# A change to a kernel

A Trainium2 kernel in raw Bass. Each change is traced through the code before it is run; then its result is given, and at the end why.

## The inputs

From the reference program:

~~~python
kernel_name = 'mk_flamingo_gated_d4_seqx_r8_5355d6'
~~~

The reference program's inputs, by name, type and shape:

~~~text
x: float32 [2, 256, 512]
ctx_4096: float32 [2, 512, 512]
g_xattn: float32 [4]
g_ffn: float32 [4]
L0_xattn_Wq: float32 [512, 4096]
L0_xattn_Wk: float32 [512, 512]
L0_xattn_Wv: float32 [512, 512]
L0_xattn_Wo: float32 [4096, 512]
L0_ffn_W_org: float32 [512, 512]
L0_ffn_lora_down: float32 [8, 512, 64]
L0_ffn_lora_up: float32 [8, 64, 512]
L0_ffn_lora_keys: float32 [8, 128]
L0_ffn_Wq: float32 [128, 512]
L1_xattn_Wq: float32 [1536, 512]
L1_xattn_Wk: float32 [384, 512]
L1_xattn_Wv: float32 [384, 512]
L1_xattn_Wo: float32 [512, 1536]
L1_ffn_route_w: float32 [8, 512]
L1_ffn_A: float32 [8, 16, 512]
L1_ffn_Bw: float32 [8, 512, 16]
L2_xattn_Wq: float32 [512, 512]
L2_xattn_Wk: float32 [512, 128]
L2_xattn_Wv: float32 [512, 128]
L2_xattn_Wo: float32 [512, 512]
L2_ffn_gate_w: float32 [1376, 512]
L2_ffn_up_w: float32 [1376, 512]
L2_ffn_down_w: float32 [512, 1376]
L2_ffn_gate_a: float32 [16, 512]
L2_ffn_gate_b: float32 [1376, 16]
L2_ffn_up_a: float32 [16, 512]
L2_ffn_up_b: float32 [1376, 16]
L2_ffn_down_a: float32 [16, 1376]
L2_ffn_down_b: float32 [512, 16]
L3_xattn_x1_scale: float32 [1]
L3_xattn_x1_zp: float32 [1]
L3_xattn_x2_scale: float32 [1]
L3_xattn_x2_zp: float32 [1]
L3_ffn_w_gate: float32 [1376, 512]
L3_ffn_w_up: float32 [1376, 512]
L3_ffn_w_down: float32 [512, 1376]
~~~

## The kernel

This version passes the check below. Parts that the changes do not touch are left out, as marked.

~~~python
from contextlib import ExitStack
import concourse.bass as bass
from concourse import mybir
ALU = mybir.AluOpType
ACT = mybir.ActivationFunctionType
AX = mybir.AxisListType
F32 = mybir.dt.float32
# ... lines 8 to 13 stand in the diff
B = 2
ROWS = 512
RT = ROWS // P
CTX = 512
S = CTX + ROWS // B
VT = S // P
HI, LO = 0, 1
PAIRS = ((HI, HI), (HI, LO), (LO, HI))
FH = 1376
FT = -(-FH // P)
FPAD = FT * P
QCH = 3 * FT
MXB = 32
NQ = D // MXB
RNE = 1.5 * 2.0 ** 23
# ... lines 29 to 31 left out
class Count:
    def __init__(self, sem):
        self.sem, self.n, self.it, self.per = sem, 0, None, 0
    def enter(self, it, per):
        self.it, self.per, self.base, self.n = it, per, self.n, 0
    def leave(self, trips):
        assert self.n == self.per, (self.sem, self.n, self.per)
        self.n, self.it = self.base + trips * self.per, None
    def at(self, n):
        return n if self.it is None else self.it * self.per + (self.base + n)
    def inc(self, instruction):
        instruction.then_inc(self.sem, 1)
        self.n += 1
        return self.n
    def wait(self, engine, n=None):
        engine.wait_ge(self.sem, self.at(self.n if n is None else n))
# ... lines 48 to 54 left out
        inner, last = {}, {}
# ... lines 56 to 64 left out
        self.place = {j: i + 1 for i, j in enumerate(order)}
# ... lines 66 to 82 left out
A0 = Attention("l0", 32, 4, 128)
A1 = Attention("l1", 16, 4, 96)
TAIL_BANKS = (7, 3, 4, 5)
AHEAD = 3
def build(nc, t, out):
    with ExitStack() as ctx:
        sems = {}
        def sem(name):
            if name not in sems:
                sems[name] = ctx.enter_context(nc.semaphore(name))
            return sems[name]
        def sb(name, shape, dt=F32, scope=ctx):
            return scope.enter_context(nc.sbuf_tensor(name, shape, dt))
        ps = ctx.enter_context(nc.psum_tensor("ps", [P, 8, 512], F32))
        w3gu = nc.dram_tensor("w3gu", (2, FPAD, D), BF16, kind="Internal").ap()
        w3d = nc.dram_tensor("w3d", (D, FPAD), BF16, kind="Internal").ap()
        def bank(b, n=512, p=P):
            return ps[0:p, b, 0:n]
        ident = sb("ident", [P, P])
        x = sb("x", [P, RT, D])
        xn = sb("xn", [P, RT, D])
# ... lines 104 to 106 left out
        stat = sb("stat", [P, RT, 6])
        mv = sb("mv", [P, RT, 2])
        vare = sb("vare", [P, RT])
        rstd = sb("rstd", [P, RT])
        neghalf = sb("neghalf", [P, RT])
        one = sb("one", [P, 1])
        dve_seq = Count(sem("dve_seq"))
# ... lines 114 to 142 left out
        with ExitStack() as grp:
            sb("kept", [P, 10, 512], F32, grp)
            worg = sb("worg", [P, KT, D], F32, grp)
            down = sb("down", [P, KT, D], F32, grp)
# ... lines 147 to 157 left out
        with ExitStack() as grp:
            wa = sb("wa", [P, KT, 136], F32, grp)
            wb = sb("wb", [P, D], F32, grp)
            top = sb("top", [P, RT, 1], F32, grp)
# ... lines 162 to 189 left out
        f2gb = sb("f2gb", [32, FT, 2, P])
        f2a_raw = sb("f2a_raw", [P, KT, 32])
        wguT = sb("wguT", [P, 2, KT, FPAD], BF16)
        wdT = sb("wdT", [P, FT, D], BF16)
        identb = sb("identb", [P, P], BF16)
        amax = sb("amax", [P, 64])
        minv = sb("minv", [P, 64])
        mscale = sb("mscale", [P, 3, 64], BF16)
# ... lines 198 to 203 stand in the diff
        rowc = sb("rowc", [P, RT])
        with ExitStack() as grp:
# ... lines 206 to 213 left out
            fh = sb("fh", [P, D], F32, grp)
            f2h = sb("f2h", [P, 2, 2, D], F32R, grp)
# ... lines 216 to 229 stand in the diff
        def layer_done(v, counter, value):
            v.wait_ge(counter, value)
            v.sem_inc(sem("layer_done"), 1)
# ... lines 233 to 243 stand in the diff
            for r in range(RT):
# ... lines 245 to 259 stand in the diff
            for r in range(RT):
                if u == 0 and r == 0:
                    pe.wait_ge(sem("const"), 4)
                pe.wait_ge(sem("rows_ready"), RT * u + r + 1)
                for k in range(KT):
                    last = nc.tensor.transpose(ps[:, first + r, k * P:(k + 1) * P], xn[:, r, k * P:(k + 1) * P], ident[:])
                last.then_inc(sem("turned"), 1)
        def turn_act(a, u, plain=False):
            for r in range(RT):
                a.wait_ge(sem("turned"), RT * u + r + 1)
                to = (xTf if plain else xT[:, HI])[:, :, r * P:(r + 1) * P]
                nc.scalar.activation(to, bank(TURN_BANK.get(u, 0) + r).rearrange("p (k c) -> p k c", k=KT),
                                     ACT.Copy).then_inc(sem("xT_hi"), 1)
        def turn_dve(v, u):
            for r in range(RT):
                v.wait_ge(sem("xT_hi"), RT * u + r + 1)
                nc.vector.tensor_tensor(xT[:, LO, :, r * P:(r + 1) * P],
                                        bank(TURN_BANK.get(u, 0) + r).rearrange("p (k c) -> p k c", k=KT),
                                        xT[:, HI, :, r * P:(r + 1) * P].bitcast(F32),
                                        ALU.subtract).then_inc(sem("xT_lo"), 1)
        EXP = 0x7F800000
        def blocks(ap):
            return ap.rearrange("p (b c) -> p b c", c=MXB)
        def per_block(ap):
            return ap.unsqueeze(2).to_broadcast([ap.shape[0], ap.shape[1], MXB])
# ... lines 285 to 291 left out
        def at(it, A, name, n):
            before = A0.kv * att_per(A0)["raw" if name.startswith("raw") else name] if A is A1 else 0
            return it * att_per(A)[name] + (before + n + (name in credit))
# ... lines 295 to 298 left out
        def att_total(A):
            return at(A.kv - 1, A, "w", A.jobs)
        def over_heads(engine, A, stream, between=None):
# ... lines 302 to 308 left out
        def att_sp(sp, A):
# ... lines 310 to 314 left out
            def store_weights(it, u):
                sp.wait_ge(sem("w3_done"), A.tile(it, u) * 4 + 8)
                sp.sem_inc(sem("w3_turn"), 1)
                gate_up = w3gu.rearrange("w (f p) n -> p f w n", p=P)
                down = w3d.rearrange("(k p) (f c) -> p f k c", p=P, c=P)
# ... lines 320 to 349 left out
        def att_pool(g, A, layer_norm):
# ... lines 351 to 367 left out
            def split(it, entries):
                for j in entries:
                    w, h = A.stream[j]
                    if w in "kv":
                        dst, src = wkv[:, j, :, 0:KT * A.hd], raw[:, j % 2, 0:KT * A.hd]
                        g.wait_ge(s["kv_full"], at(it, A, "kv_full", 0))
                    elif w == "q":
                        dst, src = wq[:, h % 2, :, 0:KT * A.hd], raw[:, j % 2, 0:KT * A.hd]
                        g.wait_ge(s["w_full"], at(it, A, "w_full", A.place["Q", h - 2, 0] if h >= 2 else 0))
                    else:
                        dst, src = wo[0:A.hd, h % 2], raw[0:A.hd, j % 2, :]
# ... lines 379 to 437 left out
                def wait(name, n):
                    pe.wait_ge(s[name], at(it, A, name, n))
# ... lines 440 to 506 left out
        def kv_dst(A, part, c):
# ... lines 508 to 512 left out
            src = bank(4 + c - 3, 4 * hd).rearrange("p (j d) -> p j d", j=4)
# ... lines 514 to 518 left out
        def att_act(a, A, gate):
            s = {n: sem(f"att_{n}") for n in att_per(A)}
            hd = A.hd
            def keys_or_values(it, c, full):
                a.wait_ge(s["kv_full"], at(it, A, "kv_full", full))
                to, src = kv_dst(A, HI, c)
# ... lines 525 to 538 left out
                def wait(name, n):
                    a.wait_ge(s[name], at(it, A, name, n))
# ... lines 541 to 575 left out
        def att_dve(v, A):
            s = {n: sem(f"att_{n}") for n in att_per(A)}
            hd = A.hd
            def keys_or_values(it, c, his):
                v.wait_ge(s["kv_hi"], at(it, A, "kv_hi", his))
                to, src = kv_dst(A, LO, c)
# ... lines 582 to 625 left out
            def head(it, ahead):
                def wait(name, n):
                    v.wait_ge(s[name], at(it, A, name, n))
                for n, inner, job in A.steps:
# ... lines 630 to 639 left out
                    if 2 <= n < A.items + 2:
# ... lines 641 to 643 left out
                        nc.vector.tensor_tensor(to, ps[:, 4:6, 0:S // 2].rearrange("p a (j c) -> p a j c", j=3),
                                                hi, ALU.subtract).then_inc(s["pT"], 1)
                    if n >= 5 and n % 2 == 1:
# ... lines 647 to 649 left out
                        nc.vector.tensor_tensor(oT[0:hd, h % 2, LO, b * 256:(b + 1) * 256], bank(6, 256, hd),
                                                oT[0:hd, h % 2, HI, b * 256:(b + 1) * 256].bitcast(F32),
                                                ALU.subtract).then_inc(s["oT"], 1)
# ... lines 653 to 659 left out
                    if job:
                        work(it, job)
                    if ahead and A.items <= n < A.items + 3:
# ... lines 663 to 668 stand in the diff
                keys_or_values(0, c, c + 1)
# ... lines 670 to 673 left out
        def mlp0_sp(sp):
            sp.wait_ge(sem("layer_done"), 1)
            for dst, name in ((down, "f0_down"), (worg, "f0_worg"), (up, "f0_up"), (fwq, "f0_wq")):
                sp.dma_start(dst[:], t[name].rearrange("(k p) n -> p k n", p=P)).then_inc(sem(name), 16)
# ... lines 678 to 736 left out
        def mlp0_dve(v):
            v.wait_ge(sem("xT_hi"), RT * 2)
            nc.vector.tensor_reduce(msum[:], xTf[:].rearrange("p k (b n) -> p k b n", b=B), AX.X,
                                    ALU.add).then_inc(sem("f0_msum"), 1)
# ... lines 741 to 746 left out
            nc.vector.tensor_scalar(coef[:], soft[:, 0:8], soft[:, 10:11], None, ALU.mult).then_inc(sem("f0_coef"), 1)
# ... lines 748 to 753 left out
            for k in range(KT):
                v.wait_ge(sem("f0_h"), k + 1)
                for b in range(B):
                    nc.vector.tensor_scalar(hT[:, k, b * 256:(b + 1) * 256], ps[:, k, b * 256:(b + 1) * 256],
                                            spread[:, k, b:b + 1], None, ALU.mult).then_inc(sem("f0_hT"), 1)
# ... lines 759 to 765 stand in the diff
            sp.dma_start(wb[:], t["f1_b"]).then_inc(sem("f1_b"), 16)
# ... lines 767 to 783 left out
        def mlp1_act(a):
            a.wait_ge(sem("f1_turned"), 1)
            nc.scalar.activation(whT[:], bank(0), ACT.Copy).then_inc(sem("f1_whT"), 1)
        def mlp1_dve(v):
# ... lines 788 to 803 left out
            dve_seq.inc(nc.vector.tensor_tensor(hit[:], hit[:], top[:].to_broadcast([P, RT, 8]), ALU.mult))
            dve_seq.wait(v)
            for r in range(RT):
                nc.vector.tensor_tensor(wh[:, r, :].rearrange("p (e n) -> p e n", e=8),
                                        ps[:, 4 + r, 0:P].rearrange("p (e n) -> p e n", e=8),
                                        hit[:, r, :].unsqueeze(2).to_broadcast([P, 8, 16]),
                                        ALU.mult).then_inc(sem("f1_wh"), 1)
# ... lines 811 to 817 stand in the diff
                sp.dma_start(dst[:], t[name].rearrange("(k p) n -> p k n", p=P)).then_inc(sem(name), 16)
        def att2_pool(g):
            g.wait_ge(sem("layer_done"), 4)
# ... lines 821 to 864 left out
        def att2_pe(pe):
# ... lines 866 to 930 left out
            def rows(g, before, n):
# ... lines 932 to 1010 left out
                    a.wait_ge(sem("layer_done"), 4)
# ... lines 1012 to 1074 left out
        def att2_dve(v):
# ... lines 1076 to 1089 left out
            def rows(g):
# ... lines 1091 to 1094 left out
                nc.vector.tensor_tensor(
# ... lines 1096 to 1098 left out
                    ALU.mult).then_inc(sem("l2_rows"), 1)
# ... lines 1100 to 1102 left out
            for n in range(STEPS2):
# ... lines 1104 to 1107 left out
                if i == 2 and g:
                    rows(g - 1)
            rows(G2 - 1)
            v.wait_ge(sem("l2_rows"), G2)
            v.sem_inc(sem("rows_ready"), RT)
        def att2_out_dve(v):
# ... lines 1114 to 1122 stand in the diff
            step(nc.vector.tensor_reduce(amax[:, 0:nb], blocks(src), AX.X, ALU.max, apply_absolute_value=True))
            step(nc.vector.tensor_scalar(amax[:, 0:nb], amax[:, 0:nb], 2.0 ** -100, None, ALU.max))
            dve_seq.inc(nc.vector.tensor_scalar(minv[:, 0:nb].bitcast(U32), amax[:, 0:nb].bitcast(U32), EXP, EXP,
# ... lines 1126 to 1146 stand in the diff
            for j in range(3):
                sp.dma_start(f2raw[:, j], t["f2_w"][j]).then_inc(sem(f"f2_raw{j}"), 16)
            sp.dma_start(f2gb[:], t["f2_gb"].rearrange("j r (w n) -> r j w n", w=2)).then_inc(sem("f2_gb"), 16)
            sp.dma_start(f2a_raw[:], t["f2_a"].rearrange("(k p) n -> p k n", p=P)).then_inc(sem("f2_a"), 16)
        def mlp2_sp(sp):
            sp.wait_ge(sem("layer_done"), 5)
            sp.dma_start(f2db[:], t["f2_db"]).then_inc(sem("f2_db"), 16)
            sp.dma_start(sz[:], t["l3_sz"].partition_broadcast(P)).then_inc(sem("l3_sz"), 16)
            sp.dma_start(ctxn[:], t["ctx"].rearrange("(c p) n -> p c n", p=P)).then_inc(sem("l3_ctx"), 16)
            sp.wait_ge(sem("w3_stored"), 32 * FT + 32)
            for j in range(3, FT):
# ... lines 1158 to 1160 left out
                if j in (4, 5):
                    sp.dma_start_transpose(wguT[:, j - 4], w3gu[j - 4]).then_inc(sem("m3_wT"), 16)
                if j == 6:
                    sp.dma_start_transpose(wdT[:], w3d).then_inc(sem("m3_wT"), 16)
        def f2_loads(j):
            return j // 3 * 16 + 16
        def f2_split_lo(g, part, n):
            lo, hi = W_COLS[part]
            g.wait_ge(sem(f"f2_{part}_hi"), n + 1)
            nc.gpsimd.tensor_tensor(f2w[:, n % 2, LO, lo:hi], f2raw[:, n % 3, lo:hi],
                                    f2w[:, n % 2, HI, lo:hi].bitcast(F32), ALU.subtract).then_inc(
# ... lines 1172 to 1176 left out
        def mlp2_pool(g):
            g.wait_ge(sem("layer_done"), 5)
            nc.gpsimd.memset(identb[:], 0.0).then_inc(sem("constb"), 1)
            nc.gpsimd.memset(onesb[:], 1.0).then_inc(sem("constb"), 1)
            g.wait_ge(sem("constb"), 2)
            nc.gpsimd.affine_select(out=identb[:], in_=identb[:], compare_op=ALU.not_equal, fill=1.0, base=0,
                                    pattern=[[-1, P]], channel_multiplier=1).then_inc(sem("constb"), 1)
# ... lines 1184 to 1189 stand in the diff
            for r in range(RT):
                nc.tensor.matmul(bank(r), zeros[:, 0:P], zeros[:], start=True, stop=False)
# ... lines 1192 to 1198 left out
            def gate_up(j):
                pe.wait_ge(sem("f2_wg"), j + 1)
                for w in range(2):
                    if j:
                        pe.wait_ge(sem(("f2_g", "f2_h")[w]), j)
                    for k in range(KT):
                        for wp, xp in PAIRS:
                            nc.tensor.matmul(bank(4 + w), f2w[:, j % 2, wp, w * D + k * P:w * D + (k + 1) * P],
                                             xT[:, xp, k, :], start=(k == 0 and (wp, xp) == PAIRS[0]), stop=False)
                    if j == 0 and w == 0:
                        pe.wait_ge(sem("f2_aT"), 1)
                        pe.wait_ge(sem("f2_gb"), 16)
                    nc.tensor.matmul(bank(4 + w), f2gb[:, j, w, :], f2aT[:],
                                     start=False, stop=True).then_inc(sem(("f2_gate", "f2_up")[w]), 1)
            def down_tile(j):
# ... lines 1214 to 1219 left out
                for wp, hp in PAIRS:
                    last = nc.tensor.matmul(bank(6, 512, 16), f2w[:, j % 2, wp, 3 * D:3 * D + 16],
                                            f2h[:, j % 2, hp, :], start=False,
                                            stop=(j == FT - 1 and (wp, hp) == PAIRS[-1]))
                last.then_inc(sem("f2_down"), 1)
            gate_up(0)
# ... lines 1226 to 1232 stand in the diff
                nc.tensor.matmul(bank(r), f2daT[:, r * P:(r + 1) * P], f2db[:], start=False,
                                 stop=True).then_inc(sem("f2_out"), 1)
        def f2_split_hi(a, part, n):
# ... lines 1236 to 1242 left out
            nc.scalar.activation(f2w[:, n % 2, HI, lo:hi], f2raw[:, n % 3, lo:hi],
                                 ACT.Copy).then_inc(sem(f"f2_{part}_hi"), 1)
# ... lines 1245 to 1249 left out
        def mlp2_act(a):
            a.wait_ge(sem("f2_a"), 16)
            a.wait_ge(sem("layer_done"), 5)
            nc.scalar.activation(f2a[:, HI], f2a_raw[:], ACT.Copy).then_inc(sem("f2_a_hi"), 1)
        def mlp2_loop_act(a):
            a.wait_ge(sem("f2_aT_full"), 1)
            nc.scalar.activation(f2aT[:], bank(7, 512, 32), ACT.Copy).then_inc(sem("f2_aT"), 1)
            def exps(j):
                a.wait_ge(sem("f2_gate"), j + 1)
                nc.scalar.activation(fe[:], bank(4), ACT.Tanh, scale=0.5).then_inc(sem("f2_e"), 1)
            exps(0)
            for j in range(FT):
# ... lines 1262 to 1264 left out
                nc.scalar.activation(f2h[:, j % 2, HI], fh[:], ACT.Copy).then_inc(sem("f2_hi"), 1)
# ... lines 1266 to 1271 left out
            a.wait_ge(sem("f2_down"), FT)
            nc.scalar.activation(f2daT[:], bank(6, 512, 16), ACT.Copy).then_inc(sem("f2_daT"), 1)
        def mlp2_split_dve(v):
            v.wait_ge(sem("f2_a_hi"), 1)
            nc.vector.memset(zeros[:].bitcast(F32), 0.0)
            nc.vector.tensor_tensor(f2a[:, LO], f2a_raw[:], f2a[:, HI].bitcast(F32),
                                    ALU.subtract).then_inc(sem("f2_a_split"), 1)
        def consts3_dve(v):
            v.wait_ge(sem("l3_sz"), 16)
            two = sz[:].rearrange("p (a b) -> p a b", b=2)
            dve_seq.inc(nc.vector.reciprocal(inv[:], two[:, :, 0]))
            dve_seq.inc(nc.vector.tensor_scalar(zc[:, 0:2], two[:, :, 1], -1.0, 128.0, ALU.mult, ALU.add))
            dve_seq.inc(nc.vector.tensor_tensor(zc[:, 2:3], sz[:, 0:1], sz[:, 2:3], ALU.mult))
            dve_seq.wait(v)
# ... lines 1286 to 1291 stand in the diff
                dve_seq.inc(nc.vector.tensor_scalar(ctxn[:], ctxn[:], inv[:, 1:2], sz[:, 3:4], ALU.mult, ALU.add))
            if stage == 1:
                dve_seq.wait(v)
                dve_seq.inc(nc.vector.tensor_scalar(ctxn[:], ctxn[:], 0.0, 255.0, ALU.max, ALU.min))
            if stage == 2:
                dve_seq.wait(v)
                nc.vector.tensor_scalar(q2b[:], ctxn[:], RNE, RNE + 128.0, ALU.add, ALU.subtract).then_inc(
                    sem("l3_qctx"), 1)
        def mlp2_dve(v):
            for j in range(FT):
                v.wait_ge(sem("f2_e"), j + 1)
                nc.vector.scalar_tensor_tensor(fs[:], fe[:], 1.0, bank(4), ALU.add,
                                               ALU.mult).then_inc(sem("f2_g"), 1)
                v.wait_ge(sem("f2_g"), j + 1)
                v.wait_ge(sem("f2_up"), j + 1)
                nc.vector.scalar_tensor_tensor(fh[:], fs[:], 0.5, bank(5), ALU.mult,
                                               ALU.mult).then_inc(sem("f2_h"), 1)
                v.wait_ge(sem("f2_hi"), j + 1)
                nc.vector.tensor_tensor(f2h[:, j % 2, LO], fh[:], f2h[:, j % 2, HI].bitcast(F32),
# ... lines 1311 to 1400 stand in the diff
                for j in range(FT):
                    last = nc.tensor.transpose(ps[:, 6 + j // 8, :].bitcast(BF16)[:, (j % 8) * P:(j % 8 + 1) * P],
                                               hq[:, r % 2, j * P:(j + 1) * P], identb[:])
                last.then_inc(sem("m3_hturned"), 1)
                pe.wait_ge(sem("m3_hT"), 2 * r + 2)
# ... lines 1406 to 1444 stand in the diff
                                               ALU.mult).then_inc(sem("m3_g"), 1)
                v.wait_ge(sem("m3_g"), r + 1)
                v.wait_ge(sem("m3_up"), r + 1)
                nc.vector.scalar_tensor_tensor(mh[:], me[:], 0.5, flat(3), ALU.mult,
# ... lines 1449 to 1479 stand in the diff
            sp.dma_start(ctxraw[:, :, 0:CTX], context[:, :, 0:CTX]).then_inc(sem("ctx_loaded0"), 16)
            sp.dma_start(x[:], t["x"].rearrange("(r p) d -> p r d", p=P)).then_inc(sem("x_loaded"), 16)
            sp.dma_start(ctxraw[:, :, CTX:B * CTX], context[:, :, CTX:B * CTX]).then_inc(sem("ctx_loaded1"), 16)
            sp.dma_start(gates[:], t["gates"].partition_broadcast(P)).then_inc(sem("gates_loaded"), 16)
            att_sp(sp, A0)
            mlp0_sp(sp)
            att_sp(sp, A1)
            mlp1_sp(sp)
# ... lines 1488 to 1496 stand in the diff
            nc.gpsimd.memset(neghalf[:], -0.5).then_inc(sem("const"), 1)
            nc.gpsimd.memset(one[:], 1.0).then_inc(sem("const"), 1)
            g.wait_ge(sem("const"), 3)
# ... lines 1500 to 1506 stand in the diff
            mlp0_pool(g)
            att_pool(g, A1, lambda: ln_pool(g, 2))
            ln_pool(g, 3)
            att2_weights_pool(g)
            ln_pool(g, 4)
            att2_pool(g)
            att2_keys_pool(g)
            mlp2_early_pool(g)
            ln_pool(g, 5)
# ... lines 1516 to 1522 stand in the diff
            turn_pe(pe, 1)
            mlp0_pe(pe)
            att_pe(pe, A1, 2)
# ... lines 1526 to 1537 left out
        def _(a):
            for b in range(B):
                a.wait_ge(sem(f"ctx_loaded{b}"), 16)
                nc.scalar.activation(ctxT[:, HI, :, b * CTX:(b + 1) * CTX], ctxraw[:, :, b * CTX:(b + 1) * CTX],
                                     ACT.Copy).then_inc(sem("ctx_hi"), 1)
# ... lines 1543 to 1556 left out
            mlp2_early_act(a)
            turn_act(a, 5, plain=True)
# ... lines 1559 to 1566 stand in the diff
            def split_context(b):
                cols = slice(b * CTX, (b + 1) * CTX)
                v.wait_ge(sem("ctx_hi"), b + 1)
                nc.vector.tensor_tensor(ctxT[:, LO, :, cols], ctxraw[:, :, cols], ctxT[:, HI, :, cols].bitcast(F32),
# ... lines 1571 to 1605 stand in the diff
        d = w.shape[1] // n
        return w.reshape(KT, P, n, d).transpose(2, 1, 0, 3).reshape(n, P, KT * d)
    a = {k: np.asarray(v) for k, v in i.items()}
    def pad(w):
        z = np.zeros(w.shape[:-1] + (FPAD,), w.dtype)
# ... lines 1611 to 1614 left out
    def rows(w):
# ... lines 1616 to 1668 left out
~~~

## The check

Each version is built for the chip and then run in the instruction-level simulator with its race detector on. The run must end, and the outputs must be finite and agree with the reference within bounds. A version can fail by a data race, a semaphore race, a deadlock, NaN or inf, wrong values, a read of memory that it has not written, or a refusal by the build. The simulator fills memory that was never written with NaN and refuses most reads of bytes that still belong to an earlier tile.

## Change 1, to the kernel above

~~~diff
--- before.py
+++ after.py
@@ -8,6 +8,7 @@
 F32R = mybir.dt.float32r
 BF16 = mybir.dt.bfloat16
 U32 = mybir.dt.uint32
+F8 = mybir.dt.float8e4
 P = 128
 D = 512
 KT = D // P
@@ -198,6 +199,7 @@
         sz = sb("sz", [P, 4])
         inv = sb("inv", [P, 2])
         zc = sb("zc", [P, 4])
+        zs = sb("zs", [P, 4])
         q2b = sb("q2b", [P, 2 * KT, D], BF16)
         q1b = sb("q1b", [P, RT, D], BF16)
         onesb = sb("onesb", [P, P], BF16)
@@ -216,14 +218,11 @@
         with ExitStack() as grp:
             q1T = sb("q1T", [P, KT, ROWS], BF16, grp)
             colc = sb("colc", [P, B, D], F32, grp)
-            lin = sb("lin", [P, D], F32, grp)
             xqT = sb("xqT", [P, KT, ROWS], BF16, grp)
             me = sb("me", [P, FPAD], F32, grp)
             mh = sb("mh", [P, FPAD], F32, grp)
-            mx2_a = sb("mx2_a", [P, 2, FPAD], F32, grp)
-            mx2_t = sb("mx2_t", [P, 2, FPAD], F32, grp)
-            mx3_a = sb("mx3_a", [P, D], F32, grp)
-            mx3_t = sb("mx3_t", [P, D], F32, grp)
+            h8 = sb("h8", [P, FPAD], F8, grp)
+            x8 = sb("x8", [P, D], F8, grp)
             hq = sb("hq", [P, 2, FPAD], BF16, grp)
             hqT = sb("hqT", [P, FT, P], BF16, grp)
         block = ctx.enter_context(nc.Block())
@@ -233,11 +232,8 @@
         def add_to_x(r, b, gate, counter):
             nc.vector.scalar_tensor_tensor(x[:, r, :], bank(b), tg[:, gate:gate + 1], x[:, r, :],
                                            ALU.mult, ALU.add).then_inc(counter, 1)
-        def ln_dve(v, s):
-            if s == 0:
-                v.wait_ge(sem("x_loaded"), 16)
-            else:
-                v.wait_ge(sem("layer_done"), s)
+        def ln_first_dve(v):
+            v.wait_ge(sem("x_loaded"), 16)
             for r in range(RT):
                 dve_seq.inc(nc.vector.bn_stats(stat[:, r, :], x[:, r, :]))
             dve_seq.wait(v)
@@ -245,15 +241,39 @@
                 dve_seq.inc(nc.vector.bn_aggr(mv[:, r, :], stat[:, r, :]))
             dve_seq.wait(v)
             nc.vector.tensor_scalar(vare[:], mv[:, :, 1], 1e-5, None, ALU.add).then_inc(sem("ln_var"), 1)
-            v.wait_ge(sem("ln_rstd"), s + 1)
+            v.wait_ge(sem("ln_rstd"), 1)
             for r in range(RT):
                 nc.vector.tensor_scalar(xn[:, r, :], x[:, r, :], mv[:, r, 0:1], rstd[:, r:r + 1],
                                         ALU.subtract, ALU.mult).then_inc(sem("rows_ready"), 1)
+        def ln_row(s, r):
+            return 1 + RT * (s - 1) + r + 1
+        def ln_row_variance(v, s, r, counter, value):
+            v.wait_ge(counter, value)
+            dve_seq.inc(nc.vector.bn_stats(stat[:, r, :], x[:, r, :]))
+            dve_seq.wait(v)
+            dve_seq.inc(nc.vector.bn_aggr(mv[:, r, :], stat[:, r, :]))
+            dve_seq.wait(v)
+            nc.vector.tensor_scalar(vare[:, r:r + 1], mv[:, r, 1:2], 1e-5, None, ALU.add).then_inc(sem("ln_var"), 1)
+        def ln_row_out(v, s, r):
+            v.wait_ge(sem("ln_rstd"), ln_row(s, r))
+            nc.vector.tensor_scalar(xn[:, r, :], x[:, r, :], mv[:, r, 0:1], rstd[:, r:r + 1],
+                                    ALU.subtract, ALU.mult).then_inc(sem("rows_ready"), 1)
+        def ln_row_dve(v, s, r, counter, value):
+            ln_row_variance(v, s, r, counter, value)
+            if r:
+                ln_row_out(v, s, r - 1)
+            if r == RT - 1:
+                layer_done(v, counter, value)
+                ln_row_out(v, s, r)
+        def ln_first_pool(g):
+            g.wait_ge(sem("ln_var"), 1)
+            g.wait_ge(sem("const"), 4)
+            nc.gpsimd.tensor_tensor(rstd[:], vare[:], neghalf[:], ALU.pow).then_inc(sem("ln_rstd"), 1)
         def ln_pool(g, s):
-            g.wait_ge(sem("ln_var"), s + 1)
-            if s == 0:
-                g.wait_ge(sem("const"), 4)
-            nc.gpsimd.tensor_tensor(rstd[:], vare[:], neghalf[:], ALU.pow).then_inc(sem("ln_rstd"), 1)
+            for r in range(RT):
+                g.wait_ge(sem("ln_var"), ln_row(s, r))
+                nc.gpsimd.tensor_tensor(rstd[:, r:r + 1], vare[:, r:r + 1], neghalf[:, r:r + 1],
+                                        ALU.pow).then_inc(sem("ln_rstd"), 1)
         TURN_BANK = {0: 4, 2: 4, 4: 4}
         def turn_pe(pe, u):
             first = TURN_BANK.get(u, 0)
@@ -663,6 +683,8 @@
                         keys_or_values(it + 1, n - A.items, n - A.items + 1)
                 for job in A.tail:
                     work(it, job, TAIL_BANKS[job[2]])
+                    if not ahead:
+                        ln_row_dve(v, 1 if A is A0 else 3, job[2], s["w"], at(it, A, "w", A.place[job]))
                 if ahead:
                     values(it + 1)
             for c in range(3):
@@ -759,7 +781,7 @@
             for r in range(RT):
                 v.wait_ge(sem("f0_out"), r + 1)
                 add_to_x(r, 4 + r, 1, sem("added"))
-            layer_done(v, sem("added"), 1 * RT)
+                ln_row_dve(v, 2, r, sem("added"), 0 * RT + r + 1)
         def mlp1_sp(sp):
             sp.wait_ge(sem("layer_done"), 3)
             sp.dma_start(wa[:], t["f1_a"].rearrange("(k p) n -> p k n", p=P)).then_inc(sem("f1_a"), 16)
@@ -811,7 +833,7 @@
             for r in range(RT):
                 v.wait_ge(sem("f1_out"), r + 1)
                 add_to_x(r, 4 + r, 3, sem("added"))
-            layer_done(v, sem("added"), 2 * RT)
+                ln_row_dve(v, 4, r, sem("added"), 1 * RT + r + 1)
         def att2_sp(sp):
             sp.wait_ge(sem("layer_done"), 3)
             for dst, name in ((l2wkv_raw, "l2_wkv"), (l2wq_raw, "l2_wq"), (l2wo, "l2_wo")):
@@ -1114,9 +1136,11 @@
             for r in range(RT):
                 v.wait_ge(sem("l2_out"), r + 1)
                 add_to_x(r, 4 + r, 4, sem("added"))
-            layer_done(v, sem("added"), 3 * RT)
-        def mx_scale(v, src, mbits, y, a, slot=0):
+                ln_row_dve(v, 5, r, sem("added"), 2 * RT + r + 1)
+        SHIFT = 6
+        def mx_fp6(v, out, src, q8, slot):
             nb = src.shape[1] // MXB
+            top = 7.5 * 2.0 ** -SHIFT
             def step(ins):
                 dve_seq.inc(ins)
                 dve_seq.wait(v)
@@ -1126,21 +1150,12 @@
                                                 ALU.bitwise_and, ALU.bitwise_xor))
             step(nc.vector.tensor_scalar(amax[:, 0:nb].bitcast(U32), amax[:, 0:nb].bitcast(U32), EXP, None,
                                          ALU.bitwise_and))
-            dve_seq.inc(nc.vector.tensor_scalar(mscale[:, slot, 0:nb], amax[:, 0:nb], 0.25, None, ALU.mult))
-            step(nc.vector.scalar_tensor_tensor(blocks(y), blocks(src), 2.0, per_block(minv[:, 0:nb]), ALU.mult,
+            dve_seq.inc(nc.vector.tensor_scalar(mscale[:, slot, 0:nb], amax[:, 0:nb], 0.25 * 2.0 ** SHIFT, None,
                                                 ALU.mult))
-            step(nc.vector.tensor_scalar(a.bitcast(U32), y.bitcast(U32), EXP, None, ALU.bitwise_and))
-            return nc.vector.tensor_scalar(a, a, 1.0, RNE * 2.0 ** -mbits, ALU.max, ALU.mult)
-        def mx_round(engine, q, y, a, seq, waits):
-            seq.inc(engine.tensor_tensor(y, y, a, ALU.add))
-            seq.wait(waits)
-            return engine.tensor_tensor(q, y, a, ALU.subtract)
-        def mx_finish(v, q, mbits, slot=0):
-            top = (2.0 - 2.0 ** -mbits) * 4.0
-            dve_seq.inc(nc.vector.tensor_scalar(q, q, top, -top, ALU.min, ALU.max))
-            dve_seq.wait(v)
-            return nc.vector.tensor_tensor(blocks(q), blocks(q), per_block(mscale[:, slot, 0:q.shape[1] // MXB]),
-                                           ALU.mult)
+            step(nc.vector.scalar_tensor_tensor(blocks(q8), blocks(src), 2.0 ** (1 - SHIFT), per_block(minv[:, 0:nb]),
+                                                ALU.mult, ALU.mult, saturate=False))
+            step(nc.vector.tensor_scalar(q8, q8, top, -top, ALU.min, ALU.max, saturate=False))
+            return nc.vector.tensor_tensor(blocks(out), blocks(q8), per_block(mscale[:, slot, 0:nb]), ALU.mult)
         W_COLS = {"wg": (0, 2 * D), "wd": (2 * D, 3 * D + 16)}
         def mlp2_early_sp(sp):
             sp.wait_ge(sem("l2_kv_full"), 4)
@@ -1184,6 +1199,14 @@
             for n in range(2, FT):
                 f2_split_lo(g, "wg", n)
                 f2_split_lo(g, "wd", n)
+        col_banks = (7, 4)
+        def att3_columns_pe(pe, b):
+            pe.wait_ge(sem("l3_qctx"), 1)
+            pe.wait_ge(sem("f2_aT"), 1)
+            for k in range(KT):
+                last = nc.tensor.matmul(bank(col_banks[b]), onesb[:], q2b[:, KT * b + k, :], start=(k == 0),
+                                        stop=(k == KT - 1))
+            last.then_inc(sem("l3_col"), 1)
         def mlp2_pe(pe):
             pe.wait_ge(sem("f2_a_split"), 1)
             pe.wait_ge(sem("xT_lo"), 4 * RT)
@@ -1226,7 +1249,10 @@
             for j in range(1, FT):
                 gate_up(j)
                 down_tile(j - 1)
+            att3_columns_pe(pe, 0)
             down_tile(FT - 1)
+            pe.wait_ge(sem("f2_g"), FT)
+            att3_columns_pe(pe, 1)
             pe.wait_ge(sem("f2_daT"), 1)
             pe.wait_ge(sem("f2_db"), 16)
             for r in range(RT):
@@ -1286,6 +1312,8 @@
             dve_seq.inc(nc.vector.tensor_tensor(zc[:, 2:3], zc[:, 2:3], tg[:, 6:7], ALU.mult))
             dve_seq.inc(nc.vector.tensor_scalar(zc[:, 3:4], zc[:, 0:1], zc[:, 1:2], float(D), ALU.mult, ALU.mult))
             dve_seq.wait(v)
+            dve_seq.inc(nc.vector.tensor_scalar(zs[:], zc[:], zc[:, 2:3], None, ALU.mult))
+            dve_seq.wait(v)
         def quantise_context(v, stage):
             if stage == 0:
                 v.wait_ge(sem("l3_ctx"), 16)
@@ -1311,90 +1339,96 @@
                                         ALU.subtract).then_inc(sem("f2_lo"), 1)
                 if 2 <= j < 5:
                     quantise_context(v, j - 2)
+            for b in range(B):
+                v.wait_ge(sem("l3_col"), b + 1)
+                nc.vector.tensor_scalar(colc[:, b, :], bank(col_banks[b]), zs[:, 0:1], None,
+                                        ALU.mult).then_inc(sem("l3_colc"), 1)
+            def quantise_row(r):
+                ln_row_out(v, 6, r)
+                v.wait_ge(sem("rows_ready"), RT * 7 + r + 1)
+                dve_seq.inc(nc.vector.tensor_scalar(xn[:, r, :], xn[:, r, :], inv[:, 0:1], sz[:, 1:2],
+                                                    ALU.mult, ALU.add))
+                dve_seq.wait(v)
+                dve_seq.inc(nc.vector.tensor_scalar(xn[:, r, :], xn[:, r, :], 0.0, 255.0, ALU.max, ALU.min))
+                dve_seq.wait(v)
+                nc.vector.tensor_scalar(q1b[:, r, :], xn[:, r, :], RNE, RNE + 128.0, ALU.add,
+                                        ALU.subtract).then_inc(sem("l3_q1"), 1)
             for r in range(RT):
                 v.wait_ge(sem("f2_out"), r + 1)
                 add_to_x(r, r, 5, sem("added"))
+                ln_row_variance(v, 6, r, sem("added"), 3 * RT + r + 1)
+                if r:
+                    quantise_row(r - 1)
             layer_done(v, sem("added"), 4 * RT)
+            quantise_row(RT - 1)
         out_banks = (6, 7, 4, 5)
+        def row_sum(r, n=1):
+            return ps[:, r, 256:256 + n]
         def att3_pe(pe):
-            pe.wait_ge(sem("l3_qctx"), 1)
-            pe.wait_ge(sem("layer_done"), 6)
-            for b in range(B):
-                for k in range(KT):
-                    last = nc.tensor.matmul(bank(4 + b), onesb[:], q2b[:, KT * b + k, :], start=(k == 0),
-                                            stop=(k == KT - 1))
-                last.then_inc(sem("l3_col"), 1)
-            pe.wait_ge(sem("l3_q1"), 1)
-            for r in range(RT):
+            def turn(r):
+                pe.wait_ge(sem("l3_q1"), r + 1)
                 for k in range(KT):
                     last = nc.tensor.transpose(bank(r, 256).bitcast(BF16)[:, k * P:(k + 1) * P],
                                                q1b[:, r, k * P:(k + 1) * P], identb[:])
                 last.then_inc(sem("b_turned"), 1)
-            for r in range(RT):
+            def product(r):
                 pe.wait_ge(sem("b_T"), r + 1)
-                if r == 2:
-                    pe.wait_ge(sem("l3_colc"), 2)
+                for k in range(KT):
+                    last = nc.tensor.matmul(row_sum(r, 2), q1T[:, k, r * P:(r + 1) * P], onesb[:, 0:2],
+                                            start=(k == 0), stop=(k == KT - 1))
+                last.then_inc(sem("l3_sum"), 1)
+                if r < 3:
+                    pe.wait_ge(sem("l3_colc"), min(r, 2))
                 for k in range(KT):
                     last = nc.tensor.matmul(bank(out_banks[r]), q1T[:, k, r * P:(r + 1) * P],
                                             q2b[:, KT * (r // 2) + k, :], start=(k == 0), stop=(k == KT - 1))
                 last.then_inc(sem("l3_out"), 1)
-        def turn_b_act(a, u, dst):
-            for r in range(RT):
-                a.wait_ge(sem("b_turned"), RT * u + r + 1)
-                nc.scalar.activation(dst[:, :, r * P:(r + 1) * P],
-                                     bank(r, 256).bitcast(BF16).rearrange("p (k c) -> p k c", k=KT),
-                                     ACT.Copy).then_inc(sem("b_T"), 1)
-        def att3_dve(v):
-            for b in range(B):
-                v.wait_ge(sem("l3_col"), b + 1)
-                nc.vector.tensor_scalar(colc[:, b, :], bank(4 + b), zc[:, 0:1], None,
-                                        ALU.mult).then_inc(sem("l3_colc"), 1)
-            v.wait_ge(sem("rows_ready"), RT * 8)
-            dve_seq.inc(nc.vector.tensor_scalar(xn[:], xn[:], inv[:, 0:1], sz[:, 1:2], ALU.mult, ALU.add))
+            pe.wait_ge(sem("layer_done"), 6)
+            turn(0)
+            for r in range(RT):
+                if r + 1 < RT:
+                    turn(r + 1)
+                product(r)
+        def turn_b_act(a, r):
+            a.wait_ge(sem("b_turned"), r + 1)
+            nc.scalar.activation(q1T[:, :, r * P:(r + 1) * P],
+                                 bank(r, 256).bitcast(BF16).rearrange("p (k c) -> p k c", k=KT),
+                                 ACT.Copy).then_inc(sem("b_T"), 1)
+        def att3_dve_row(v, r):
+            v.wait_ge(sem("l3_sum"), r + 1)
+            nc.vector.tensor_scalar(rowc[:, r:r + 1], row_sum(r), zs[:, 1:2], zs[:, 3:4], ALU.mult,
+                                    ALU.add).then_inc(sem("l3_rowc"), 1)
+            v.wait_ge(sem("l3_rowc"), r + 1)
+            dve_seq.inc(nc.vector.scalar_tensor_tensor(x[:, r, :], colc[:, r // 2, :], rowc[:, r:r + 1], x[:, r, :],
+                                                       ALU.add, ALU.add))
+            v.wait_ge(sem("l3_out"), r + 1)
             dve_seq.wait(v)
-            dve_seq.inc(nc.vector.tensor_scalar(xn[:], xn[:], 0.0, 255.0, ALU.max, ALU.min))
-            dve_seq.wait(v)
-            nc.vector.tensor_scalar(q1b[:], xn[:], RNE, RNE + 128.0, ALU.add, ALU.subtract).then_inc(sem("l3_q1"), 1)
-            v.wait_ge(sem("l3_q1"), 1)
-            dve_seq.inc(nc.vector.tensor_reduce(rowc[:], q1b[:], AX.X, ALU.add))
-            dve_seq.wait(v)
-            dve_seq.inc(nc.vector.tensor_scalar(rowc[:], rowc[:], zc[:, 1:2], zc[:, 3:4], ALU.mult, ALU.add))
-            v.wait_ge(sem("l3_colc"), 2)
-            for r in range(RT):
-                v.wait_ge(sem("l3_out"), r + 1)
-                dve_seq.wait(v)
-                dve_seq.inc(nc.vector.tensor_tensor(lin[:], bank(out_banks[r]), colc[:, r // 2, :], ALU.add))
-                dve_seq.wait(v)
-                dve_seq.inc(nc.vector.tensor_scalar(lin[:], lin[:], rowc[:, r:r + 1], zc[:, 2:3], ALU.add, ALU.mult))
-                dve_seq.wait(v)
-                dve_seq.inc(nc.vector.tensor_tensor(x[:, r, :], lin[:], x[:, r, :], ALU.add))
-            layer_done(v, dve_seq.sem, dve_seq.n)
+            nc.vector.scalar_tensor_tensor(x[:, r, :], bank(out_banks[r]), zc[:, 2:3], x[:, r, :], ALU.mult,
+                                           ALU.add).then_inc(sem("l3_added"), 1)
+            ln_row_variance(v, 7, r, sem("l3_added"), r + 1)
         def flat(b, n=FPAD):
             return ps[:, b:b + 3, :].rearrange("p a c -> p (a c)")[:, 0:n]
         def mlp3_pe(pe):
-            for r in range(RT):
+            def turn(r):
                 pe.wait_ge(sem("m3_xq"), r + 1)
                 for k in range(KT):
-                    last = nc.tensor.transpose(bank(r, 256).bitcast(BF16)[:, k * P:(k + 1) * P],
+                    last = nc.tensor.transpose(bank(6, 256).bitcast(BF16)[:, k * P:(k + 1) * P],
                                                q1b[:, r, k * P:(k + 1) * P], identb[:])
-                last.then_inc(sem("b_turned"), 1)
+                last.then_inc(sem("m3_xturned"), 1)
             def gate_up(r):
-                pe.wait_ge(sem("b_T"), 2 * RT)
+                pe.wait_ge(sem("m3_xT"), r + 1)
                 for w in range(2):
                     if r:
                         pe.wait_ge(sem(("m3_g", "m3_h")[w]), r)
+                    else:
+                        pe.wait_ge(sem(("l3_rowc", "l3_added")[w]), (3, RT)[w])
                     for lo in range(0, FPAD, 512):
                         hi = min(lo + 512, FPAD)
                         for k in range(KT):
                             last = nc.tensor.matmul(flat(3 * w)[:, lo:hi], xqT[:, k, r * P:(r + 1) * P],
                                                     wguT[:, w, k, lo:hi], start=(k == 0), stop=(k == KT - 1))
                     last.then_inc(sem(("m3_gate", "m3_up")[w]), 1)
-            pe.wait_ge(sem("m3_wT"), 3 * 16)
-            gate_up(0)
-            gate_up(1)
-            for r in range(RT):
-                if r + 2 < RT:
-                    gate_up(r + 2)
+            def down(r):
                 pe.wait_ge(sem("m3_hq"), r + 1)
                 if r:
                     pe.wait_ge(sem("m3_added"), r)
@@ -1406,39 +1440,44 @@
                 for j in range(FT):
                     last = nc.tensor.matmul(bank(7), hqT[:, j, :], wdT[:, j, :], start=(j == 0), stop=(j == FT - 1))
                 last.then_inc(sem("m3_out"), 1)
+            pe.wait_ge(sem("m3_wT"), 3 * 16)
+            turn(0)
+            gate_up(0)
+            turn(1)
+            gate_up(1)
+            for r in range(RT):
+                down(r)
+                if r + 2 < RT:
+                    turn(r + 2)
+                    gate_up(r + 2)
         def mlp3_act(a):
+            def turned(r):
+                a.wait_ge(sem("m3_xturned"), r + 1)
+                nc.scalar.activation(xqT[:, :, r * P:(r + 1) * P],
+                                     bank(6, 256).bitcast(BF16).rearrange("p (k c) -> p k c", k=KT),
+                                     ACT.Copy).then_inc(sem("m3_xT"), 1)
             def exps(r):
                 a.wait_ge(sem("m3_gate"), r + 1)
+                if r:
+                    a.wait_ge(sem("m3_h"), r)
                 nc.scalar.activation(me[:], flat(0), ACT.Tanh, scale=0.5).then_inc(sem("m3_e"), 1)
+            turned(0)
             exps(0)
-            a.wait_ge(sem("m3_h"), 1)
+            turned(1)
             exps(1)
             for r in range(RT):
-                if r + 2 < RT:
-                    a.wait_ge(sem("m3_h"), r + 2)
-                    exps(r + 2)
                 a.wait_ge(sem("m3_hturned"), r + 1)
                 for b, lo, hi in ((6, 0, 8), (7, 8, FT)):
                     nc.scalar.activation(hqT[:, lo:hi, :].rearrange("p j c -> p (j c)"),
                                          ps[:, b, :].bitcast(BF16)[:, 0:(hi - lo) * P],
                                          ACT.Copy).then_inc(sem("m3_hT"), 1)
-        def mlp3_pool(g):
-            rounding = Count(sem("m3_hrounding"))
-            for r in range(RT - 1):
-                g.wait_ge(sem("m3_hscaled"), r + 1)
-                if r >= 2:
-                    g.wait_ge(sem("m3_hturned"), r - 1)
-                mx_round(nc.gpsimd, hq[:, r % 2], mx2_t[:, r % 2], mx2_a[:, r % 2], rounding,
-                         g).then_inc(sem("m3_hrounded"), 1)
-        def mlp3_dve(v):
-            v.wait_ge(sem("b_turned"), RT)
-            def quantise_rows(r):
-                v.wait_ge(sem("rows_ready"), RT * 9)
-                dve_seq.inc(mx_scale(v, xn[:, r, :], 3, mx3_t[:], mx3_a[:], 2))
-                dve_seq.wait(v)
-                dve_seq.inc(mx_round(nc.vector, q1b[:, r, :], mx3_t[:], mx3_a[:], dve_seq, v))
-                dve_seq.wait(v)
-                mx_finish(v, q1b[:, r, :], 3, 2).then_inc(sem("m3_xq"), 1)
+                if r + 2 < RT:
+                    turned(r + 2)
+                    exps(r + 2)
+        def layer3_dve(v):
+            def quantise_row(r):
+                v.wait_ge(sem("rows_ready"), RT * 8 + r + 1)
+                mx_fp6(v, q1b[:, r, :], xn[:, r, :], x8[:], 2).then_inc(sem("m3_xq"), 1)
             def hidden(r):
                 v.wait_ge(sem("m3_e"), r + 1)
                 nc.vector.scalar_tensor_tensor(me[:], me[:], 1.0, flat(0), ALU.add,
@@ -1449,31 +1488,31 @@
                                                ALU.mult).then_inc(sem("m3_h"), 1)
                 v.wait_ge(sem("m3_h"), r + 1)
                 if r >= 2:
-                    v.wait_ge(sem("m3_hrounded"), r - 1)
-                mx_scale(v, mh[:], 3, mx2_t[:, r % 2], mx2_a[:, r % 2], r % 2).then_inc(sem("m3_hscaled"), 1)
-            def quantised(r):
-                if r < RT - 1:
-                    v.wait_ge(sem("m3_hrounded"), r + 1)
-                else:
-                    v.wait_ge(sem("m3_hscaled"), RT)
                     v.wait_ge(sem("m3_hturned"), r - 1)
-                    dve_seq.inc(mx_round(nc.vector, hq[:, r % 2], mx2_t[:, r % 2], mx2_a[:, r % 2], dve_seq, v))
-                    dve_seq.wait(v)
-                mx_finish(v, hq[:, r % 2], 3, r % 2).then_inc(sem("m3_hq"), 1)
+                mx_fp6(v, hq[:, r % 2], mh[:], h8[:], r % 2).then_inc(sem("m3_hq"), 1)
             def add(r):
                 v.wait_ge(sem("m3_out"), r + 1)
                 add_to_x(r, 7, 7, sem("m3_added"))
-            for r in range(RT):
-                quantise_rows(r)
+            att3_dve_row(v, 0)
+            att3_dve_row(v, 1)
+            ln_row_out(v, 7, 0)
+            quantise_row(0)
+            att3_dve_row(v, 2)
+            ln_row_out(v, 7, 1)
+            att3_dve_row(v, 3)
+            ln_row_out(v, 7, 2)
+            ln_row_out(v, 7, 3)
+            quantise_row(1)
             hidden(0)
-            for r in range(RT):
-                if r + 1 < RT:
-                    hidden(r + 1)
-                quantised(r)
-                if r:
-                    add(r - 1)
-            add(RT - 1)
-            layer_done(v, sem("m3_added"), RT)
+            quantise_row(2)
+            hidden(1)
+            add(0)
+            quantise_row(3)
+            hidden(2)
+            add(1)
+            hidden(3)
+            add(2)
+            add(3)
         @block.sync
         def _(sp):
             context = t["ctxT"].rearrange("(k p) n -> p k n", p=P)
@@ -1488,9 +1527,11 @@
             att2_sp(sp)
             mlp2_early_sp(sp)
             mlp2_sp(sp)
-            sp.wait_ge(sem("layer_done"), 8)
-            sp.dma_start(out.rearrange("(r p) d -> p r d", p=P), x[:]).then_inc(sem("stored"), 16)
-            sp.wait_ge(sem("stored"), 16)
+            rows = out.rearrange("(r p) d -> p r d", p=P)
+            for r in range(RT):
+                sp.wait_ge(sem("m3_added"), r + 1)
+                sp.dma_start(rows[:, r, :], x[:, r, :]).then_inc(sem("stored"), 16)
+            sp.wait_ge(sem("stored"), RT * 16)
         @block.gpsimd
         def _(g):
             nc.gpsimd.memset(ident[:], 0.0).then_inc(sem("const"), 1)
@@ -1500,7 +1541,7 @@
             nc.gpsimd.affine_select(out=ident[:], in_=ident[:], compare_op=ALU.not_equal, fill=1.0, base=0,
                                     pattern=[[-1, P]], channel_multiplier=1).then_inc(sem("const"), 1)
             def before_output_weights():
-                ln_pool(g, 0)
+                ln_first_pool(g)
                 g.wait_ge(sem("ctx_split"), 2)
             att_pool(g, A0, before_output_weights)
             ln_pool(g, 1)
@@ -1516,7 +1557,6 @@
             mlp2_pool(g)
             ln_pool(g, 6)
             ln_pool(g, 7)
-            mlp3_pool(g)
         @block.tensor
         def _(pe):
             att_pe(pe, A0, 0)
@@ -1559,8 +1599,8 @@
             mlp2_act(a)
             turn_act(a, 6)
             mlp2_loop_act(a)
-            turn_b_act(a, 0, q1T)
-            turn_b_act(a, 1, xqT)
+            for r in range(RT):
+                turn_b_act(a, r)
             mlp3_act(a)
         @block.vector
         def _(v):
@@ -1571,35 +1611,25 @@
                                         ALU.subtract).then_inc(sem("ctx_split"), 1)
             credits(v, "vector", A0)
             split_context(0)
-            ln_dve(v, 0)
+            ln_first_dve(v)
             split_context(1)
             turn_dve(v, 0)
             v.wait_ge(sem("gates_ready"), 1)
             v.wait_ge(sem("ctx_split"), 2)
             att_dve(v, A0)
-            layer_done(v, sem("att_w"), att_total(A0))
-            ln_dve(v, 1)
             mlp0_dve(v)
-            ln_dve(v, 2)
             turn_dve(v, 2)
             att_dve(v, A1)
-            layer_done(v, sem("att_w"), att_total(A1))
-            ln_dve(v, 3)
             mlp1_dve(v)
-            ln_dve(v, 4)
             att2_kv_dve(v)
             turn_dve(v, 4)
             att2_dve(v)
             att2_out_dve(v)
-            ln_dve(v, 5)
             mlp2_split_dve(v)
             consts3_dve(v)
             turn_dve(v, 6)
             mlp2_dve(v)
-            ln_dve(v, 6)
-            att3_dve(v)
-            ln_dve(v, 7)
-            mlp3_dve(v)
+            layer3_dve(v)
 def layouts(i):
     import numpy as np
     def per_head(w, n):
~~~

### Trace

1. The diff, hunk by hunk.
- An `F8` dtype is added, plus `zs` [P,4]. `lin`, `mx2_*` and `mx3_*` go; `h8` [P,1408] and `x8` [P,512] in fp8 arrive.
- `ln_dve` becomes `ln_first_dve` plus per-row helpers on `ln_var`, `ln_rstd`, `rows_ready`. `ln_pool` goes per row.
- Attention tails, `mlp0`, `mlp1` and `att2_out` call `ln_row_dve`.
- `mx_scale`/`mx_round`/`mx_finish` become `mx_fp6`.
- `att3_columns_pe` moves into `mlp2_pe`, on banks 7 and 4. `colc` and `q1b` are now written in `mlp2_dve`.
- `att3_pe` gets `row_sum` in bank r, columns 256 and 257. `mlp3` transposes go to bank 6.
- `mlp3_pool` is removed, and the output is stored per row.

2. Layer norm counts. `ln_row(s, r)` is 1+4(s-1)+r+1. The first norm gives `ln_var` 1; s=1 gives 2..5; s=7 gives 26..29. Pool increments `ln_rstd` once per wait, so both counters run alike. `rows_ready`: norms 0..4 give 20, att2 adds 4, norm 5 ends at 28, norm 6 at 32, norm 7 at 36. The readers use `RT * 7 + r + 1` (29..32) and `RT * 8 + r + 1` (33..36). They match.

3. Can `vare` or `rstd` be overwritten early? DVE writes `vare[:, r]` for s only after it has waited on `ln_rstd` for s-1. Pool writes `rstd[:, r]` after `ln_var`, whose increment follows the previous DVE read in a strict FIFO queue. Different rows are different bytes. No conflict.

4. Does the per-row wait make a cycle with Pool? DVE now waits on `ln_rstd` before `layer_done` is given. Hence Pool must not need that `layer_done` before `ln_pool`. Visible: `att2_pool` waits 4 after `ln_pool(g, 4)`, and `mlp2_pool` waits 5 after `ln_pool(g, 5)`. For s=2 the norm sits in the callback of `att_pool(g, A1, ...)`. The group's `kept` of 10x512 floats leaves room for weights fetched ahead, which suggests that earlier entries need no `layer_done` 2. Lines 351 to 367 are left out; no printed line closes a cycle.

5. Tail rows. `ln_row_dve(v, 1 or 3, job[2], s["w"], at(..., A.place[job]))` gives `layer_done` at `job[2]` 3. The construction of `A.tail` is left out; `TAIL_BANKS[job[2]]` with four banks fits four row jobs. Turn 1 writes banks 0..3. Row 3 reuses bank 3, which tail row 1 read before row 3's norm. Turn 2 row r goes to bank 4+r, already read by `add_to_x` and waited on through `added`. Turn 6 row r goes to bank r, whose ACT read from turn 5 precedes `l2_out`. Matmuls complete in order, so `xT` is free when `turned` fires. These hold.

6. fp6 arithmetic. The XOR gives `minv` = 2·2^-e. With factor 2^(1-6), |y| lies below 8·2^-6. E2M3 has minimum normal 1 and step 1/8; scaled by 2^-6 this is 2^-6 and 2^-9, the same as e4m3's normal limit and subnormal step. The clamp at 7.5·2^-6 and the scale 0.25·2^6·2^e restore the value. Each operation that reads an earlier result is behind `step`; `x8`, `h8` and `mscale` are reused by DVE alone. The same numbers result.

7. Column sums. Bank 7 last held the `f2aT` source; `pe.wait_ge(sem("f2_aT"), 1)` covers it. Bank 4 is covered by `f2_g` ≥ 11. `onesb` is set by Pool, which waits `constb` 2 before the later f2 splits that PE waits on. DVE waits `l3_col` 1 and 2 after its j loop. PE reaches the second after `down_tile(10)`, for which DVE has already given `f2_lo`. No cycle.

8. `colc` lives in the layer-3 group, and is now written before `layer_done` 6. Its bytes are 4096..8191 of the group, after `q1T` (4·512·2 = 4096). What does the mlp2 group hold there? `fh` and `f2h` come after eight omitted lines, so the tenant is hidden. If it is `f2raw`, those bytes are slot 0 and the `wg` part of slot 1, dead once `gate_up(10)` has run, which precedes `l3_col` 1. If it were `f2w` slot 0, `down_tile(10)` would still read it. The printed lines do not decide this, and it stays a risk.

9. Layer 3 algebra. `zs` = zc·zc2, so x gains zc2·out + zs0·col + zs1·row + zs3, equal to the old (out + colc + rowc)·zc2. Row sums of integers through bf16 ones are exact in fp32. `att3_dve_row` has no wait on `l3_colc`. DVE completes in FIFO order and has since waited on later `dve_seq` counts, as the uncounted `memset(zeros...)` ahead of `f2_a_split` also relies on.

10. att3 banks. `row_sum(r)` starts a group in bank r after `b_T` r+1, so ACT's read is over. Outputs: bank 6 after `f2_daT`; bank 7 after `l3_colc` 1; bank 4 after 2; bank 5 was read before `f2_h`. r=0 waits for value 0, which always holds. `q1b` row 0 is rewritten after `l3_out` 1 and 2, beyond the transposes that read it.

11. mlp3 by hand. `turn(0)` writes bank 6 after `m3_xq` 1, given after DVE waited `l3_added` 1. `gate_up(0)` takes banks 0..2 after `l3_rowc` 3, and 3..5 after `l3_added` 4. `turn(1)` follows `m3_xT` 1; `down(0)` follows `m3_xT` 2. `turn(2)` follows `m3_hT` 2.
DVE: `quantise_row(1)`, `hidden(0)`, `quantise_row(2)`, `hidden(1)`, `add(0)`. PE: `down(0)` needs `m3_hq` 1, `turn(2)` needs `m3_xq` 3, both given. `hidden(2)` needs `m3_e` 3: ACT reaches `exps(2)` after hT 0, with `m3_h` 2 given. Last: `down(3)` needs `m3_added` 3 and `m3_hq` 4, both before `add(3)`. No cycle. `hq` slots wait `m3_hturned` r-1; `me` waits `m3_h` r.

12. Store. Row r is sent after `m3_added` r+1 and never written again. Four DMAs give 64, the only value waited for. Space shrinks by far more than it grows.

13. Weighing. No printed line yields a fault. The riskiest access is `colc[:, 0]` over the mlp2 group before `layer_done` 6, guarded only by `v.wait_ge(sem("l3_col"), b + 1)`; if it fails, it fails as a data race. Second is a Pool cycle hidden in `att_pool`. The forecast is a pass.

Verdict before the run: it passes the check (chance of passing: 74 in 100).

### Result

The version passed the check. It also gave the right result on a Trainium2 chip.

## Why change 1 passed

A near version failed with a data race:

~~~text
PsumBankConflict: PSUM bank conflict (core 0): DVE READ(ps) and the earlier PE WRITE(ps) both use PSUM bank 3, partitions 0-31, and nothing orders them: the earlier instruction is PE instruction #7450 and engine DVE is only synchronized with PE instructions through #7438.
Prior Instruction I-7550 :  PE Matmult out=[dt.float32@ps_set+1794:[[4096, 128], [1, 2]]] in=[dt.bfloat16@onesb_set:[[128, 128], [1, 2]], dt.bfloat16@q1T_set+1664:[[2048, 128], [1, 128]]] start_tensor_calc=False stop_tensor_calc=True tile_size=(128, 128) tile_position=(0, 0)  update:S[l3_sum]++1
[cut]
~~~

From that version to this one:

~~~diff
--- before.py
+++ after.py
@@ -1364,5 +1364,5 @@
         out_banks = (6, 7, 4, 5)
         def row_sum(r, n=1):
-            return ps[:, 3, 256 + 2 * r:256 + 2 * r + n]
+            return ps[:, r, 256:256 + n]
         def att3_pe(pe):
             def turn(r):
@@ -1397,6 +1397,7 @@
         def att3_dve_row(v, r):
             v.wait_ge(sem("l3_sum"), r + 1)
-            dve_seq.inc(nc.vector.tensor_scalar(rowc[:, r:r + 1], row_sum(r), zs[:, 1:2], zs[:, 3:4], ALU.mult, ALU.add))
-            dve_seq.wait(v)
+            nc.vector.tensor_scalar(rowc[:, r:r + 1], row_sum(r), zs[:, 1:2], zs[:, 3:4], ALU.mult,
+                                    ALU.add).then_inc(sem("l3_rowc"), 1)
+            v.wait_ge(sem("l3_rowc"), r + 1)
             dve_seq.inc(nc.vector.scalar_tensor_tensor(x[:, r, :], colc[:, r // 2, :], rowc[:, r:r + 1], x[:, r, :],
                                                        ALU.add, ALU.add))
@@ -1420,6 +1421,6 @@
                     if r:
                         pe.wait_ge(sem(("m3_g", "m3_h")[w]), r)
-                    elif w:
-                        pe.wait_ge(sem("l3_added"), RT)
+                    else:
+                        pe.wait_ge(sem(("l3_rowc", "l3_added")[w]), (3, RT)[w])
                     for lo in range(0, FPAD, 512):
                         hi = min(lo + 512, FPAD)
~~~

The easiest place to break was the PSUM bank of the row sums. PE issues `turn(r + 1)` and then `product(r)`, so it can write the sum of row 1 while DVE still reads the sum of row 0. The version is safe there because `return ps[:, r, 256:256 + n]` gives each row its own bank.

The near version used `ps[:, 3, 256 + 2 * r:256 + 2 * r + n]`, which puts all rows in bank 3. Its message names offset 1794 = 3·512 + 258, the sum of row 1. The `q1T_set+1664` operand (3·512 + 128) is k = 3 of that row. DVE was ordered only through #7438. The 12 instructions up to #7450 fit four output matmuls, four transposes and four sum matmuls, so the DVE read is likely `row_sum(0)`. Different columns do not help. The Trainium skill's PSUM page states the rule, and the message confirms it: two engines on one bank and quadrant must be ordered.

The move puts sums into banks 0 to 2, which `gate_up(0)` overwrites. The `l3_rowc` increment and the wait for `(3, RT)[w]` order that: value 3 covers rows 0 to 2. `l3_added` at 4 covers bank 3. Removing only this wait was not run.

The trace in hindsight. Steps 10 and 11 decide it: step 10 places `row_sum(r)` in bank r, and step 11 puts `gate_up(0)` behind `l3_rowc` 3 and `l3_added` 4. The trace never asked what a shared sum bank would do, and step 13 ranked `colc` as the riskiest access instead. Step 4 rested on left-out lines and a guess from `kept`; step 8 rested on left-out lines about the bytes under `colc`; step 5 leaned on the unseen `A.tail`. The simulator run met no cycle and no race there, which settles those doubts for the checker; the chip run shows only a right result. The shared-bank fault is absent here, since each row has its own bank.

To carry over. When a change pipelines small PSUM results per row, check the bank of each one, not its columns, against the next row's PE write, and check that the next phase's first write to each such bank waits for the read.
